# A change to a kernel

A Trainium2 kernel in raw Bass. Each change is traced through the code before it is run; then its result is given, and at the end why.

## The inputs

From the reference program:

~~~python
kernel_name = 'mk_gnn_resnorm_d1_gnn_r64_1f30db'
_drawn_inputs = setup_inputs
def setup_inputs(seed: int=0):
    np.random.seed(seed)
    _w = jnp.asarray
    def _rec_inputs():
        import jax
        import jax.numpy as jnp
        _gk = jax.random.key(seed)
        x = -0.0002117 + 1 * jax.random.normal(jax.random.fold_in(_gk, 1), (100000, 256), jnp.float32)
        src = jax.random.randint(jax.random.fold_in(_gk, 2), (25000,), 0, 100000, jnp.int32)
        dst = jnp.minimum((100000 * jax.random.uniform(jax.random.fold_in(_gk, 3), (25000,)) ** 2.0).astype(jnp.int32), 99999)
        _o = jnp.argsort(dst, stable=True)
        src = src[_o]
        dst = dst[_o]
        edge_weight = 3.40706e-05 + 0.0312496 * jax.random.normal(jax.random.fold_in(_gk, 12), (25000,), jnp.float32)
        return (x, src, dst, edge_weight)
    x, src, dst, edge_weight = _rec_inputs()
    def _L0_gnn_setup():
        import jax, jax.numpy as jnp
        import numpy as np
        N = 100000
        E = 50000
        C_IN = 256
        C_OUT = 256
        CONV_ORDER = 3
        key = jax.random.key(seed)
        k1, k2, k3, k4, k5 = jax.random.split(key, 5)
        x = jax.random.normal(k1, (N, C_IN), dtype=jnp.float32)
        edge_row = jax.random.randint(k2, (E,), 0, N, dtype=jnp.int32)
        edge_col = jax.random.randint(k3, (E,), 0, N, dtype=jnp.int32)
        edge_val = jax.random.normal(k4, (E,), dtype=jnp.float32) * (1.0 / 32.0)
        fan_in, fan_out = (C_IN, C_OUT)
        bound = 1.414 * np.sqrt(6.0 / (fan_in + fan_out))
        weight = jax.random.uniform(k5, (C_IN, C_OUT, 1 + CONV_ORDER), dtype=jnp.float32, minval=-bound, maxval=bound)
        return {'x': x, 'edge_row': edge_row, 'edge_col': edge_col, 'edge_val': edge_val, 'weight': weight}
    _L0_gnn_all = _L0_gnn_setup()
    _L0_gnn_in = {k: v for k, v in _L0_gnn_all.items() if k in ('weight',)}
    del _L0_gnn_all
    return {'x': x, 'src': src, 'dst': dst, 'edge_weight': edge_weight, 'L0_gnn_weight': _L0_gnn_in['weight']}
def setup_inputs(seed=0):
    import zlib
    import numpy as np
    out = dict(_drawn_inputs(seed))
    spreads = {}
    factors = {'edge_weight': 4.415}
    for name, (base, spread) in spreads.items():
        noise = np.random.default_rng([zlib.crc32(name.encode()), seed]).standard_normal(out[name].shape)
        drawn = base * np.exp(spread * noise) if base else spread * noise
        out[name] = jnp.asarray(drawn.astype(out[name].dtype))
    for name, factor in factors.items():
        out[name] = (out[name] * factor).astype(out[name].dtype)
    return out
~~~

## The kernel

This version passes the check below. Parts that the changes do not touch are left out, as marked.

~~~python
from contextlib import ExitStack
import concourse.bass as bass
from concourse import mybir
P = 128
F32 = mybir.dt.float32
F16 = mybir.dt.float16
BF16 = mybir.dt.bfloat16
I32 = mybir.dt.int32
ALU = mybir.AluOpType
ACT = mybir.ActivationFunctionType
EPS = 1e-5
UNROLL = 4
NOWHERE = 1 << 20
def step_done(eng, sems, it, j, back=0, by=1):
    times = it + (j - back) // len(sems) + 1
    if isinstance(times, int) and times <= 0:
        return
    eng.wait_ge(sems[(j - back) % len(sems)], times * by)
def gnn_program(nc, x, row, col, value, weight, out):
    N, C = x.shape
    E = row.shape[0]
    CO = weight.shape[1]
    HOPS = weight.shape[2] - 1
    KC = C // P
    TILES = -(-E // (P * UNROLL)) * UNROLL
    E_PAD = TILES * P
    STEPS = 2 * TILES
    ITS = STEPS // UNROLL
    PH = TILES // UNROLL
    ROWS = 2 * P
    DENSE = N // ROWS
    TAIL = N - DENSE * ROWS
    TAIL_P = TAIL // 2
    META = TILES + UNROLL
    NT = -(-N // P)
    EROWS = TILES // 2
    LO = 256
    HI = N // LO + 2
# ... lines 39 to 47 stand in the diff
    place_of = nc.dram_tensor("place_of", (NT * P, 1), I32, kind="Internal").ap()
    h2_cols = nc.dram_tensor("h2_cols", (E_PAD, C), F32, kind="Internal").ap()
    by_lo = nc.dram_tensor("by_lo", (E_PAD, REC), I32, kind="Internal").ap()
    by_row = nc.dram_tensor("by_row", (E_PAD, REC), I32, kind="Internal").ap()
    row_line = nc.dram_tensor("row_line", (E_PAD,), F32, kind="Internal").ap()
    with ExitStack() as ctx:
        def sb(name, shape, dt=F32):
            return ctx.enter_context(nc.sbuf_tensor(name, shape, dt))
        def sem(name):
            return ctx.enter_context(nc.semaphore(name))
        def sems(name, n=UNROLL):
            return [sem(f"{name}{i}") for i in range(n)]
        ident = sb("ident", [P, P])
        w_raw = sb("w_raw", [P, KC, CO * (HOPS + 1)])
        w_sb = sb("w_sb", [P, HOPS + 1, KC, CO])
        eps = sb("eps", [P, 1])
# ... lines 64 to 95 stand in the diff
        a_idx = sb("a_idx", [P, UNROLL, 3], I32)
        q_src = sb("q_src", [P, UNROLL], I32)
        q_got = sb("q_got", [P, UNROLL], I32)
# ... lines 99 to 110 stand in the diff
        mv = sb("mv", [P, 2, 2, 2])
        std = sb("std", [P, 2, 2])
        rstd = sb("rstd", [P, 2, 2])
# ... lines 114 to 120 left out
        ps_x = [ctx.enter_context(nc.psum_tensor(f"ps_x{i}", [P, 4, P], F32)) for i in range(2)]
        ps_y = [ctx.enter_context(nc.psum_tensor(f"ps_y{i}", [P, 2, CO], F32)) for i in range(2)]
        ps_h = [ctx.enter_context(nc.psum_tensor(f"ps_h{i}", [P, 4, P], F32)) for i in range(2)]
        ps_r = [ctx.enter_context(nc.psum_tensor(f"ps_r{i}", [P, 4, P], F32)) for i in range(2)]
        pads_set = sem("pads_set")
        edges_in = sem("edges_in")
        w_in = sem("w_in")
# ... lines 128 to 140 stand in the diff
        line_out = sem("line_out")
        table_out = sem("table_out")
        shifted = sem("shifted")
# ... lines 144 to 147 left out
        meta_ready = sem("meta_ready")
# ... lines 149 to 160 left out
        stats_ready = sems("stats_ready", 2)
# ... lines 162 to 184 left out
        def dense_nodes(d):
            return P if not isinstance(d, int) or d < DENSE else TAIL_P if d == DENSE else 0
# ... lines 187 to 192 left out
        def _(sp):
            sp.wait_ge(pads_set, 1)
            full = E // TILES
            for tile, a in ((row_in, row), (col_in, col), (val_in, value)):
                sp.dma_start(tile[0:full, :], a[0:full * TILES].rearrange("(p t) -> p t", t=TILES)
                             ).then_inc(edges_in, 16)
                sp.dma_start(tile[full:full + 1, 0:E - full * TILES],
                             a[full * TILES:E].rearrange("(o n) -> o n", o=1)).then_inc(edges_in, 16)
# ... lines 201 to 203 left out
            sp.dma_start(place_of.rearrange("(p t) o -> p (t o)", p=P), nowhere[:]).then_inc(table_out, 16)
            def dense(dit, jd):
                d = dit * 2 + jd
                fixed = isinstance(d, int)
                slot = (jd + 1) % 2
                if (not fixed or d + 1 <= DENSE) and not (fixed and d == 0):
                    step_done(sp, x_turned, dit, jd, 1)
                    if fixed and d + 1 == DENSE:
                        sp.dma_start(x_in[0:TAIL_P, slot], tail_of(x)).then_inc(x_landed[slot], 16)
                    else:
                        sp.dma_start(x_in[:, slot], dense_rows(x, d + 1)).then_inc(x_landed[slot], 16)
                if not fixed or d > 0:
                    step_done(sp, y_ready, dit, jd, 1)
                    if fixed and d - 1 == DENSE:
                        sp.dma_start(tail_of(out), y_out[0:TAIL_P, slot]).then_inc(y_stored[slot], 16)
                    else:
# ... lines 220 to 234 stand in the diff
            sp.dma_start(next_r[0:EROWS - 1], by_row[1:1 + (EROWS - 1) * 2 * P, :].rearrange(
                "(r n) w -> r n w", n=2 * P)).then_inc(records_in, 16)
            sp.dma_start(next_r[EROWS - 1:EROWS, 0:2 * P - 1], by_row[1 + (EROWS - 1) * 2 * P:E_PAD, :].rearrange(
                "(o n) w -> o n w", o=1)).then_inc(records_in, 16)
# ... lines 239 to 254 stand in the diff
                slot = (j - 1) % UNROLL
                if hop:
                    step_done(sp, h_row_ready, it, j, 1)
                    if hop == 1:
                        sp.dma_start(h1_rows[bass.ds((t - 1) * P, P), :], h_row[:, slot]).then_inc(h_stored[slot], 16)
                    else:
                        at = (t - 1 - TILES) * P
                        sp.dma_start(h2_rows[bass.ds(at, P), :], h_row[:, slot]).then_inc(h_stored[slot], 16)
                        sp.dma_start(h2_cols[bass.ds(at, P), :], hT[:, slot].rearrange("p k n -> p (k n)")
                                     ).then_inc(hT_stored[slot], 16)
            for j in range(UNROLL):
# ... lines 266 to 272 stand in the diff
                for j in range(UNROLL):
                    step(it, j, 1)
            for j in range(UNROLL):
# ... lines 276 to 287 stand in the diff
            sp.dma_start(h2_cols[E_PAD - P:E_PAD, :], hT[:, last].rearrange("p k n -> p (k n)")
                         ).then_inc(hT_stored[last], 16)
            for j in range(UNROLL):
                sp.wait_ge(h_stored[j], 16 * ITS)
                sp.wait_ge(hT_stored[j], 16 * PH)
            for jd in range(2):
                sp.wait_ge(x_turned[jd], (DENSE - jd) // 2 + 1)
                sp.wait_ge(y_summed[jd], (DENSE - jd) // 2 + 1)
            def load_h(i, slot):
                sp.dma_start(h1_in[:, slot], h1_rows[bass.ds(i * P, P), :]).then_inc(c_h_landed[slot], 16)
# ... lines 298 to 312 left out
            for j in range(UNROLL):
                sp.wait_ge(c_stored[j], 16 * PH)
        @block.gpsimd
        def _(pool):
            nc.gpsimd.memset(ident[:], 0.0)
            nc.gpsimd.memset(ones[:], 1.0).then_inc(consts_set, 1)
            nc.gpsimd.iota(counter_i[:], pattern=[[1, HI]], base=0, channel_multiplier=0).then_inc(counter_set, 1)
# ... lines 320 to 328 left out
            def go():
                pool.sem_inc(pool_goes, 1)
            def gather(dst_ap, rows, idx, limit, landed):
                nc.gpsimd.indirect_dma_start(
                    dst_ap, None, rows[:, :], bass.IndirectOffsetOnAxis(ap=idx, axis=0),
                    bounds_check=limit, oob_is_err=False).then_inc(landed, 16)
            def scatter(rows, idx, limit, src_ap, landed):
                nc.gpsimd.indirect_dma_start(
# ... lines 337 to 344 stand in the diff
                    for j in range(UNROLL):
                        sort(it, j, rows)
            pool.wait_ge(table_out, 16)
            def hop1(it, j):
                step_done(pool, h_summed, it, j, UNROLL)
                step_done(pool, staged, it, j)
                go()
# ... lines 352 to 358 left out
            for j in range(UNROLL):
                pool.wait_ge(t_landed[j], 16 * PH)
# ... lines 361 to 366 left out
            for j in range(UNROLL):
                pool.wait_ge(h_stored[j], 16 * PH)
# ... lines 369 to 382 left out
            for j in range(2):
                pool.wait_ge(y_stored[j], 16 * ((DENSE - j) // 2 + 1))
# ... lines 385 to 407 left out
        def _(pe):
            pe.wait_ge(setup_done, 2)
            pe.wait_ge(consts_set, 3)
            def turn_x(dit, jd):
                n = dense_nodes(dit * 2 + jd)
                if not n:
                    return
                step_done(pe, x_landed, dit, jd, by=16)
                step_done(pe, xT_ready, dit, jd, 2)
                for r in range(2):
                    for k in range(KC):
                        last = nc.tensor.transpose(ps_x[jd][:, 2 * r + k, 0:n],
                                                   x_in[0:n, jd, r, k * P:(k + 1) * P], ident[0:n, 0:n])
                last.then_inc(x_turned[jd], 1)
            def sum_y(dit, jd):
                n = dense_nodes(dit * 2 + jd)
                if not n:
                    return
                step_done(pe, xT_ready, dit, jd)
                step_done(pe, y_ready, dit, jd, 2)
                for r in range(2):
                    for k in range(KC):
                        last = nc.tensor.matmul(ps_y[jd][0:n, r], xT[:, jd, r, k, 0:n],
                                                w_sb[:, 0, k], start=(k == 0), stop=(k == KC - 1))
                last.then_inc(y_summed[jd], 1)
            def dense(dit):
                for jd in range(2):
                    sum_y(dit, jd)
# ... lines 436 to 461 stand in the diff
                for n, a in enumerate((col_r, tidx_r, row_r, val_r)):
                    last = nc.tensor.transpose(ps_r[half][:, n, 0:EROWS], a[:, half * P:(half + 1) * P],
                                               ident[0:EROWS, 0:EROWS])
            last.then_inc(meta_turned, 1)
            pe.wait_ge(meta_ready, 1)
            def turn_h(it, j):
# ... lines 468 to 470 left out
                for k in range(KC):
                    last = nc.tensor.transpose(ps_r[b][:, k], hT[:, (j - 1) % UNROLL, k], ident[:])
                last.then_inc(h_turned[(j - 1) % UNROLL], 1)
            def sum_h(it, j):
                step_done(pe, g_landed, it, j, by=16)
                step_done(pe, s_built, it, j)
                step_done(pe, hT_ready, it, j, 2)
                for k in range(KC):
# ... lines 479 to 501 stand in the diff
            step_done(pe, y_ready, DITS - 2, 1)
            for j in (UNROLL - 2, UNROLL - 1):
                step_done(pe, h_row_ready, ITS - 1, j)
            def turn_all(it, j):
                step_done(pe, c_x_landed, it - ITS, j, by=16)
                step_done(pe, c_h_landed, it - ITS, j, by=2 * 16)
                step_done(pe, h_row_ready, it, j, 2)
                for k in range(KC):
                    cols = slice(k * P, (k + 1) * P)
                    nc.tensor.transpose(ps_x[j % 2][:, k], x_dst[:, j, cols], ident[:])
                    last = nc.tensor.transpose(ps_x[j % 2][:, KC + k], h1_in[:, j, cols], ident[:])
                last.then_inc(h_turned[j], 1)
            def sum_all(it, j):
# ... lines 515 to 520 left out
                for n, lhsT in enumerate(operands):
                    last = nc.tensor.matmul(ps_y[b][:, 0], lhsT, w_sb[:, n // KC, n % KC],
                                            start=(n == 0), stop=(n == len(operands) - 1))
                last.then_inc(c_y_summed[slot], 1)
# ... lines 525 to 536 left out
        def _(act):
# ... lines 538 to 551 left out
            def norm(dit, jd):
# ... lines 553 to 557 left out
                for r in range(2):
                    last = nc.scalar.activation(y_out[0:n, jd, r], ps_y[jd][0:n, r], ACT.Identity,
                                                bias=nmr[0:n, jd, r:r + 1], scale=rstd[0:n, jd, r:r + 1])
                last.then_inc(y_ready[jd], 1)
            def dense(dit):
                for jd in range(2):
                    put_xT(dit + (jd + 1) // 2, (jd + 1) % 2)
                    deviation(dit, jd)
                    norm(dit, jd)
# ... lines 567 to 574 stand in the diff
                step_done(act, h_stored, it, j, 1 + UNROLL, by=16)
# ... lines 576 to 582 stand in the diff
                    deviation(dit, jd)
                else:
                    put_xT(dit + (jd + 1) // 2, (jd + 1) % 2)
                    put_h_row(it, j)
# ... lines 587 to 598 stand in the diff
                step_done(act, c_y_summed, it - ITS, j, UNROLL)
                nc.scalar.activation(cT[:, j], ps_x[j % 2][:], ACT.Copy).then_inc(h_row_ready[j], 1)
# ... lines 601 to 609 left out
            for jd in range(2):
                act.wait_ge(y_stored[jd], 16 * ((DENSE - jd) // 2 + 1))
# ... lines 612 to 621 left out
        def _(dve):
            nc.vector.memset(row_in[:], PAD_ROW)
            nc.vector.memset(col_in[:], 0)
            nc.vector.memset(val_in[:], 0.0)
            nc.vector.memset(nowhere[:], NOWHERE).then_inc(pads_set, 1)
# ... lines 627 to 632 stand in the diff
            dve.wait_ge(counter_set, 1)
            nc.vector.tensor_copy(counter[:], counter_i[:])
            nc.vector.tensor_copy(counter_h[:], counter_i[:]).then_inc(counter_set, 1)
            dve.wait_ge(edges_in, 6 * 16)
            dve.wait_ge(meta_cleared, 1)
            nc.vector.tensor_copy(rec[:, :, 0], row_in[:])
            nc.vector.tensor_copy(rec[:, :, 1], col_in[:])
            nc.vector.tensor_copy(rec[:, :, 2].bitcast(F32), val_in[:]).then_inc(digits_set, 1)
# ... lines 641 to 646 left out
            for k in range(KC):
                block_k = w_sb[:, 0, k, k * P:(k + 1) * P]
                last = nc.vector.tensor_tensor(block_k, block_k, ident[:], ALU.add)
            last.then_inc(setup_done, 1)
            dve.wait_ge(counter_set, 2)
            dve.wait_ge(digits_set, 1)
            def digits(n):
                if n == 0:
                    nc.vector.tensor_scalar(digit_i[:], rec[:, :, 0], LO - 1, None, ALU.bitwise_and
                                            ).then_inc(digits_set, 1)
                else:
# ... lines 658 to 673 stand in the diff
                total = ps_h[1].rearrange("p k n -> p (k n)")[:, 0:width]
                lower = ps_r[1].rearrange("p k n -> p (k n)")[:, 0:width]
                nc.vector.tensor_tensor_scan(upto[:, 0:width], ones_w[:, 0:width], total, 0.0,
                                             ALU.mult, ALU.add).then_inc(upto_set, 1)
                dve.wait_ge(upto_set, 3 * n + 1)
                nc.vector.tensor_tensor(upto[:, 0:width], upto[:, 0:width], total, ALU.subtract).then_inc(upto_set, 1)
# ... lines 680 to 699 stand in the diff
                    return
                step_done(dve, y_summed, dit, jd)
# ... lines 702 to 708 stand in the diff
                    return
# ... lines 710 to 749 stand in the diff
            nc.vector.tensor_copy(row_r[:], rec_r[:, :, 0]).then_inc(cols_f, 1)
            nc.vector.tensor_copy(col_r[:], rec_r[:, :, 1])
            nc.vector.tensor_copy(val_r[:], rec_r[:, :, 2].bitcast(F32))
            nc.vector.tensor_tensor(last_r[:], rec_r[:, :, 0], next_r[:, :, 0], ALU.not_equal).then_inc(shifted, 1)
            dve.wait_ge(shifted, 1)
            nc.vector.scalar_tensor_tensor(tidx_r[:], row_r[:], float(-NOWHERE), last_r[:],
                                           ALU.add, ALU.mult).then_inc(shifted, 1)
            dve.wait_ge(shifted, 2)
            nc.vector.tensor_scalar(tidx_r[:], tidx_r[:], float(NOWHERE), None, ALU.add).then_inc(cols_f, 1)
# ... lines 759 to 761 left out
            for half in range(2):
# ... lines 763 to 766 left out
                last = nc.vector.tensor_copy(v_col[:, tiles], ps_r[half][:, 3, 0:EROWS])
            last.then_inc(meta_ready, 1)
            dve.wait_ge(meta_ready, 1)
            def stage(it, j):
                step_done(dve, g_landed, it, j, UNROLL, by=16)
                step_done(dve, t_landed, it, j, UNROLL, by=16)
                nc.vector.tensor_copy(a_idx[:, j], meta[:, bass.ds(it * UNROLL + j, 1), 0:3].rearrange(
                    "p o n -> p (o n)")).then_inc(staged[j], 1)
            def ask_later(i, j):
                nc.vector.tensor_copy(q_src[:, j:j + 1], meta[:, bass.ds(i, 1), 0]).then_inc(q_used[j], 1)
            def use_place(it, j):
                i = it * UNROLL + (j - TILES)
                step_done(dve, q_landed, it - PH, j, by=16)
                nc.vector.scalar_tensor_tensor(v_col[:, bass.ds(i + TILES, 1)], q_got[:, j:j + 1], float(E_PAD),
                                               v_col[:, bass.ds(i, 1)], ALU.is_lt, ALU.mult)
                nc.vector.tensor_copy(h_idx[:, j:j + 1], q_got[:, j:j + 1])
                nc.vector.tensor_copy(meta[:, bass.ds(i, 1), 3], q_got[:, j:j + 1])
                ask_later(i + UNROLL, j)
            def build(it, j, hop):
                i = it * UNROLL + (j - (hop - 1) * TILES)
                if hop == 1:
                    step_done(dve, row_landed, it, j // 2, by=16)
                if hop == 2:
                    step_done(dve, q_used, it - PH + 1, j)
                nc.vector.tensor_scalar(S[:, j], row_b[:, bass.ds(i * P + 1, P)], r_col[:, bass.ds(i, 1)],
                                        v_col[:, bass.ds(i + (TILES if hop > 1 else 0), 1)],
                                        ALU.is_equal, ALU.mult)
                nc.vector.tensor_scalar(same[:, j], row_b[:, bass.ds(i * P + 1, P)], row_b[:, bass.ds(i * P, 1)],
                                        None, ALU.is_equal).then_inc(s_built[j], 1)
            def carry(it, j):
# ... lines 797 to 799 left out
                for k in range(KC):
                    last = nc.vector.scalar_tensor_tensor(
                        hT[:, j, k], same[:, j], hT[:, (j - 1) % UNROLL, k, P - 1:P], ps_h[j % 2][:, k],
                        ALU.mult, ALU.add)
# ... lines 804 to 852 stand in the diff
                nc.vector.tensor_copy(c_idx[:, j], meta[:, bass.ds(it * UNROLL + (j - STEPS), 1), 1:4].rearrange(
                    "p o n -> p (o n)")).then_inc(c_staged[j], 1)
            def c_measure(it, j):
# ... lines 856 to 858 left out
                step_done(dve, c_stored, it - ITS, j, 1 + UNROLL, by=16)
# ... lines 860 to 862 left out
            def c_factors(it, j):
# ... lines 864 to 867 left out
                nc.vector.scalar_tensor_tensor(nmr[:, b, 0:1], mv[:, b, 0, 0:1], -1.0, rstd[:, b, 0:1],
                                               ALU.mult, ALU.mult).then_inc(c_nmr_ready[slot], 1)
# ... lines 870 to 878 left out
            for j in range(UNROLL):
                dve.wait_ge(q_used[j], PH + 1)
                dve.wait_ge(hT_stored[j], 16 * PH)
# ... lines 882 to 894 left out
def kernel(**inputs):
# ... lines 896 to 905 left out
    shape = inputs['x'].shape
# ... lines 907 to 910 left out
~~~

## The check

Each version is built for the chip and then run in the instruction-level simulator with its race detector on. The run must end, and the outputs must be finite and agree with the reference within bounds. A version can fail by a data race, a semaphore race, a deadlock, NaN or inf, wrong values, a read of memory that it has not written, or a refusal by the build. The simulator fills memory that was never written with NaN and refuses most reads of bytes that still belong to an earlier tile.

## Change 1, to the kernel above

~~~diff
--- before.py
+++ after.py
@@ -39,9 +39,11 @@
     PAD_ROW = (HI - 1) * LO
     REC = 4
     FITS = ITS + PH
-    DITS = 2 * ITS
+    KITS = (PH - 1) // 2
+    SDITS = 2 * (KITS + PH)
+    DITS = SDITS + PH + 1
     assert C == 2 * P and CO == 2 * P and HOPS == 3 and TILES % UNROLL == 0
-    assert 2 * (DITS - 1) <= DENSE < 2 * DITS - 1 and TAIL % 2 == 0 and 0 < TAIL_P <= P
+    assert PH % 2 == 1 and DENSE == 2 * (DITS - 1) and TAIL % 2 == 0 and 0 < TAIL_P <= P
     assert N <= PAD_ROW < NOWHERE and LO <= 512 and HI <= 512
     h1_rows = nc.dram_tensor("h1_rows", (E_PAD, C), F32, kind="Internal").ap()
     h2_rows = nc.dram_tensor("h2_rows", (E_PAD, C), F32, kind="Internal").ap()
@@ -64,32 +66,44 @@
         ident_b = sb("ident_b", [P, P], BF16)
         ones = sb("ones", [P, P])
         below = sb("below", [P, P])
-        counter_i = sb("counter_i", [P, HI], I32)
-        counter = sb("counter", [P, HI])
-        counter_h = sb("counter_h", [P, HI], F16)
-        row_in = sb("row_in", [P, TILES], I32)
-        col_in = sb("col_in", [P, TILES], I32)
-        val_in = sb("val_in", [P, TILES])
-        rec = sb("rec", [P, TILES, REC], I32)
-        digit_i = sb("digit_i", [P, TILES], I32)
-        digit = sb("digit", [P, TILES])
-        hot = sb("hot", [P, UNROLL, HI], BF16)
-        counts = sb("counts", [P, HI])
-        upto = sb("upto", [P, HI])
-        ones_w = sb("ones_w", [P, HI])
-        place = sb("place", [P, HI])
-        picked = sb("picked", [P, HI])
+        row_b = sb("row_b", [P, 1 + E_PAD])
+        taken = [1 + E_PAD]
+        def early(shape, dt=F32):
+            each = 4 // mybir.dt.size(dt)
+            n = shape[1] * (shape[2] if len(shape) > 2 else 1)
+            taken[0] -= -(-n // each)
+            a = row_b[0:shape[0], taken[0]:taken[0] + -(-n // each)]
+            if dt != F32:
+                a = a.bitcast(dt)
+            return a.rearrange("p (a b) -> p a b", b=shape[2]) if len(shape) > 2 else a
+        counter_i = early([P, HI], I32)
+        counter = early([P, HI])
+        counter_h = early([P, HI], F16)
+        row_in = early([P, TILES], I32)
+        col_in = early([P, TILES], I32)
+        val_in = early([P, TILES])
+        rec = early([P, TILES, REC], I32)
+        digit_i = early([P, TILES], I32)
+        digit = early([P, 2 * TILES])
+        hot = early([P, 2 * UNROLL, HI], BF16)
+        counts = early([P, HI])
+        upto = early([P, HI])
+        ones_w = early([P, HI])
+        place = early([P, HI])
+        picked = early([P, UNROLL, HI])
+        matched = early([P, UNROLL, TILES])
+        rec_r = early([EROWS, 2 * P, REC], I32)
+        next_r = early([EROWS, 2 * P, REC], I32)
+        val_r = early([EROWS, 2 * P])
+        col_r = early([EROWS, 2 * P])
+        row_r = early([EROWS, 2 * P])
+        last_r = early([EROWS, 2 * P])
+        tidx_r = early([EROWS, 2 * P])
+        nowhere = early([P, NT], I32)
         place_f = sb("place_f", [P, UNROLL])
+        rank_f = sb("rank_f", [P, UNROLL])
         rec_idx = sb("rec_idx", [P, UNROLL], I32)
         rec_out = sb("rec_out", [P, UNROLL, REC], I32)
-        rec_r = sb("rec_r", [EROWS, 2 * P, REC], I32)
-        next_r = sb("next_r", [EROWS, 2 * P, REC], I32)
-        val_r = sb("val_r", [EROWS, 2 * P])
-        col_r = sb("col_r", [EROWS, 2 * P])
-        row_r = sb("row_r", [EROWS, 2 * P])
-        last_r = sb("last_r", [EROWS, 2 * P])
-        tidx_r = sb("tidx_r", [EROWS, 2 * P])
-        nowhere = sb("nowhere", [P, NT], I32)
         meta = sb("meta", [P, META, 4], I32)
         r_col = sb("r_col", [P, TILES])
         v_col = sb("v_col", [P, STEPS])
@@ -99,12 +113,12 @@
         h_idx = sb("h_idx", [P, UNROLL], I32)
         c_idx = sb("c_idx", [P, UNROLL, 3], I32)
         o_idx = sb("o_idx", [P, UNROLL], I32)
-        row_b = sb("row_b", [P, 1 + E_PAD])
         gath = sb("gath", [P, UNROLL, C])
         S = sb("S", [P, UNROLL, P])
         same = sb("same", [P, UNROLL, P])
         hT = sb("hT", [P, UNROLL, KC, P])
         h_row = sb("h_row", [P, UNROLL, C])
+        wait_pad = sb("wait_pad", [P, 1])
         x_in = sb("x_in", [P, 2, 2, C])
         xT = sb("xT", [P, 2, 2, KC, P])
         stats = sb("stats", [P, 2, 2, 6])
@@ -128,13 +142,13 @@
         consts_set = sem("consts_set")
         counter_set = sem("counter_set")
         digits_set = sem("digits_set")
-        hot_built = sems("hot_built")
-        hot_used = sems("hot_used")
+        hot_built = sems("hot_built", 2)
+        hot_used = sems("hot_used", 2)
         counts_read = sem("counts_read")
         based = sem("based")
         upto_set = sem("upto_set")
-        place_moved = sems("place_moved")
-        rec_staged = sems("rec_staged")
+        places_picked = sems("places_picked", 2)
+        rec_staged = sems("rec_staged", 2)
         rec_landed = sems("rec_landed")
         records_in = sem("records_in")
         cols_f = sem("cols_f")
@@ -220,15 +234,15 @@
                         sp.dma_start(dense_rows(out, d - 1), y_out[:, slot]).then_inc(y_stored[slot], 16)
             dense(0, 0)
             dense(0, 1)
-            with sp.Fori(1, PH) as it:
-                dense(it, 0)
-                dense(it, 1)
+            with sp.Fori(1, KITS + PH) as dit:
+                dense(dit, 0)
+                dense(dit, 1)
             for j in range(UNROLL):
                 sp.wait_ge(rec_landed[j], 16 * PH)
             sp.dma_start(rec[:], by_lo.rearrange("(p t) w -> p t w", t=TILES)).then_inc(records_in, 16)
-            with sp.Fori(PH, ITS) as it:
-                dense(it, 0)
-                dense(it, 1)
+            with sp.Fori(KITS + PH, SDITS) as dit:
+                dense(dit, 0)
+                dense(dit, 1)
             for j in range(UNROLL):
                 sp.wait_ge(rec_landed[j], 16 * ITS)
             sp.dma_start(rec_r[:], by_row.rearrange("(r n) w -> r n w", n=2 * P)).then_inc(records_in, 16)
@@ -239,16 +253,18 @@
             sp.wait_ge(cols_f, 1)
             sp.dma_start(row_line.rearrange("(r n) -> r n", n=2 * P), row_r[:]).then_inc(line_out, 16)
             sp.wait_ge(line_out, 16)
+            sp.wait_ge(meta_ready, 1)
             def load_rows(pair, half):
                 sp.dma_start(row_b[:, bass.ds(1 + pair * 2 * P, 2 * P)],
                              row_line[bass.ds(pair * 2 * P, 2 * P)].rearrange("(o n) -> o n", o=1).broadcast_to((P, 2 * P))
                              ).then_inc(row_landed[half], 16)
             load_rows(0, 0)
             load_rows(1, 1)
-            def step(it, j, hop, rows_too=True):
+            def step(it, j, hop, rows_too=True, with_dense=True):
                 t = it * UNROLL + j
                 if j % 2 == 0:
-                    dense(it + ITS, j // 2)
+                    if with_dense:
+                        dense(it + SDITS, j // 2)
                     if hop == 1 and rows_too:
                         step_done(sp, row_landed, it, j // 2, by=16)
                         load_rows(it * 2 + j // 2 + 2, j // 2)
@@ -266,7 +282,7 @@
                 if j:
                     step(0, j, 1)
                 else:
-                    dense(ITS, 0)
+                    dense(SDITS, 0)
                     step_done(sp, row_landed, 0, 0, by=16)
                     load_rows(2, 0)
             with sp.Fori(1, PH - 1) as it:
@@ -276,12 +292,9 @@
                 step(PH - 1, j, 1, False)
             for j in range(UNROLL):
                 step(PH, j, 2 if j else 1, False)
-            with sp.Fori(PH + 1, ITS - 2) as it:
-                for j in range(UNROLL):
-                    step(it, j, 2)
-            for it in (ITS - 2, ITS - 1):
-                for j in range(UNROLL):
-                    step(it, j, 2)
+            with sp.Fori(PH + 1, ITS) as it:
+                for j in range(UNROLL):
+                    step(it, j, 2, with_dense=False)
             last = UNROLL - 1
             step_done(sp, h_row_ready, ITS - 1, last)
             sp.dma_start(h2_rows[E_PAD - P:E_PAD, :], h_row[:, last]).then_inc(h_stored[last], 16)
@@ -337,8 +350,9 @@
                     rows[:, :], bass.IndirectOffsetOnAxis(ap=idx, axis=0), src_ap, None,
                     bounds_check=limit, oob_is_err=False).then_inc(landed, 16)
             def sort(it, j, rows):
-                step_done(pool, rec_staged, it, j)
-                go()
+                if j % 2 == 0:
+                    pool.wait_ge(rec_staged[j // 2], it + 1)
+                    go()
                 scatter(rows, rec_idx[:, j:j + 1], limit_places, rec_out[:, j], rec_landed[j])
             for first, rows in ((0, by_lo), (PH, by_row)):
                 with pool.Fori(first, first + PH) as it:
@@ -436,26 +450,36 @@
                     turn_x(dit + (jd + 1) // 2, (jd + 1) % 2)
             def wide(bank, width):
                 return bank.rearrange("p k n -> p (k n)")[:, 0:width]
-            def count(it, j, width, first):
-                step_done(pe, hot_built, it, j)
-                nc.tensor.matmul(wide(ps_h[0], width), ident_b[:], hot[:, j, 0:width],
-                                 start=first and j == 0, stop=True, skip_group_check=True
-                                 ).then_inc(hot_used[j], 1)
+            def count(half, times, width, first=False):
+                pe.wait_ge(hot_built[half], times)
+                for j in range(UNROLL):
+                    last = nc.tensor.matmul(wide(ps_h[0], width), ident_b[:], hot[:, half * UNROLL + j, 0:width],
+                                            start=first and j == 0, stop=True, skip_group_check=True)
+                last.then_inc(hot_used[half], 1)
             for n, width in ((0, LO), (1, HI)):
-                for j in range(UNROLL):
-                    count(n * PH, j, width, True)
-                with pe.Fori(n * PH + 1, (n + 1) * PH) as it:
-                    for j in range(UNROLL):
-                        count(it, j, width, False)
+                count(0, n * (KITS + 1) + 1, width, first=True)
+                if n == 0:
+                    turn_x(0, 0)
+                    count(1, 1, width)
+                    sum_y(0, 0)
+                    turn_x(0, 1)
+                    count(0, 2, width)
+                    sum_y(0, 1)
+                    turn_x(1, 0)
+                with pe.Fori(n == 0, KITS) as g:
+                    dit = g + n * (KITS + PH)
+                    count(1, g + n * KITS + 1, width)
+                    sum_y(dit, 0)
+                    turn_x(dit, 1)
+                    count(0, g + n * (KITS + 1) + 2, width)
+                    sum_y(dit, 1)
+                    turn_x(dit + 1, 0)
                 pe.wait_ge(counts_read, n + 1)
                 nc.tensor.matmul(wide(ps_h[1], width), ones[:], counts[:, 0:width], start=True, stop=True)
                 nc.tensor.matmul(wide(ps_r[1], width), below[:], counts[:, 0:width],
                                  start=True, stop=True).then_inc(based, 1)
-                if n == 0:
-                    turn_x(0, 0)
-                    dense(0)
-                with pe.Fori(n * PH + (n == 0), (n + 1) * PH) as it:
-                    dense(it)
+                with pe.Fori(n * (KITS + PH) + KITS, (n + 1) * (KITS + PH)) as dit:
+                    dense(dit)
             pe.wait_ge(cols_f, 2)
             pe.wait_ge(upto_set, 6)
             for half in range(2):
@@ -479,23 +503,27 @@
                     last = nc.tensor.matmul(ps_h[j % 2][:, k], gath[:, j, k * P:(k + 1) * P], S[:, j],
                                             start=True, stop=True)
                 last.then_inc(h_summed[j], 1)
-            def step(it, j, behind=True):
-                dit, jd = it + ITS, j // 2
-                if j % 2 == 0:
-                    sum_y(dit, jd)
-                else:
-                    turn_x(dit + (jd + 1) // 2, (jd + 1) % 2)
+            def step(it, j, behind=True, with_dense=True):
+                dit, jd = it + SDITS, j // 2
+                if with_dense:
+                    if j % 2 == 0:
+                        sum_y(dit, jd)
+                    else:
+                        turn_x(dit + (jd + 1) // 2, (jd + 1) % 2)
                 if behind:
                     turn_h(it, j)
                 sum_h(it, j)
             for j in range(UNROLL):
                 step(0, j, j > 0)
-            with pe.Fori(1, ITS - 2) as it:
+            with pe.Fori(1, PH - 1) as it:
                 for j in range(UNROLL):
                     step(it, j)
-            for it in (ITS - 2, ITS - 1):
+            for it in (PH - 1, PH):
                 for j in range(UNROLL):
                     step(it, j)
+            with pe.Fori(PH + 1, ITS) as it:
+                for j in range(UNROLL):
+                    step(it, j, with_dense=False)
             turn_h(ITS, 0)
             step_done(pe, xT_ready, DITS - 1, 0)
             step_done(pe, y_ready, DITS - 1, 0)
@@ -567,8 +595,8 @@
             act.wait_ge(setup_done, 2)
             put_xT(0, 0)
             dense(0)
-            with act.Fori(1, ITS) as it:
-                dense(it)
+            with act.Fori(1, SDITS) as dit:
+                dense(dit)
             def put_h_row(it, j):
                 slot = (j - 1) % UNROLL
                 step_done(act, h_turned, it, j, 1)
@@ -576,7 +604,7 @@
                 nc.scalar.activation(h_row[:, slot], ps_r[(j - 1) % 2][:, 0:KC].rearrange("p k n -> p (k n)"),
                                      ACT.Copy).then_inc(h_row_ready[slot], 1)
             def step(it, j, behind=True):
-                dit, jd = it + ITS, j // 2
+                dit, jd = it + SDITS, j // 2
                 if j % 2 == 0:
                     if behind:
                         put_h_row(it, j)
@@ -587,12 +615,15 @@
                     norm(dit, jd)
             for j in range(UNROLL):
                 step(0, j, j > 0)
-            with act.Fori(1, ITS - 2) as it:
+            with act.Fori(1, PH - 1) as it:
                 for j in range(UNROLL):
                     step(it, j)
-            for it in (ITS - 2, ITS - 1):
+            for it in (PH - 1, PH):
                 for j in range(UNROLL):
                     step(it, j)
+            with act.Fori(PH + 1, ITS) as it:
+                for j in range(UNROLL):
+                    put_h_row(it, j)
             put_h_row(ITS, 0)
             def put_cT(it, j):
                 step_done(act, h_turned, it, j)
@@ -627,6 +658,7 @@
             nc.vector.memset(eps[:], EPS)
             nc.vector.memset(ones_w[:], 1.0)
             nc.vector.memset(row_b[:, 0:1], -2.0)
+            nc.vector.memset(digit[:, 0:TILES], -1.0)
             nc.vector.memset(rec[:], 0)
             nc.vector.memset(next_r[:], PAD_ROW)
             nc.vector.memset(meta[:], 0).then_inc(meta_cleared, 1)
@@ -658,16 +690,17 @@
                     nc.vector.tensor_scalar(digit_i[:], rec[:, :, 0], LO.bit_length() - 1, None,
                                             ALU.logical_shift_right).then_inc(digits_set, 1)
                 dve.wait_ge(digits_set, 2 * n + 2)
-                nc.vector.tensor_copy(digit[:], digit_i[:]).then_inc(digits_set, 1)
+                nc.vector.tensor_copy(digit[:, TILES:2 * TILES], digit_i[:]).then_inc(digits_set, 1)
                 dve.wait_ge(digits_set, 2 * n + 3)
-            def one_hot(it, n, j, width):
-                step_done(dve, hot_used, it, j, UNROLL)
-                nc.vector.tensor_scalar(hot[:, j, 0:width], counter_h[:, 0:width],
-                                        digit[:, bass.ds(it * UNROLL + (j - n * TILES), 1)], None,
-                                        ALU.is_equal).then_inc(hot_built[j], 1)
+            def one_hots(group, n, half, width):
+                for j in range(UNROLL):
+                    last = nc.vector.tensor_scalar(hot[:, half * UNROLL + j, 0:width], counter_h[:, 0:width],
+                                                   digit[:, bass.ds(group * UNROLL + (j + TILES), 1)], None,
+                                                   ALU.is_equal)
+                last.then_inc(hot_built[half], 1)
             def first_places(n, width):
-                for j in range(UNROLL):
-                    dve.wait_ge(hot_used[j], (n + 1) * PH)
+                dve.wait_ge(hot_used[0], (n + 1) * (KITS + 1))
+                dve.wait_ge(hot_used[1], (n + 1) * KITS)
                 nc.vector.tensor_copy(counts[:, 0:width], ps_h[0].rearrange("p k n -> p (k n)")[:, 0:width]
                                       ).then_inc(counts_read, 1)
                 dve.wait_ge(based, n + 1)
@@ -680,20 +713,6 @@
                 dve.wait_ge(upto_set, 3 * n + 2)
                 nc.vector.tensor_tensor(place[:, 0:width], upto[:, 0:width], lower, ALU.add).then_inc(upto_set, 1)
                 dve.wait_ge(upto_set, 3 * n + 3)
-            def sort(it, n, j, width):
-                t = it * UNROLL + (j - n * TILES)
-                d_t = digit[:, bass.ds(t, 1)]
-                step_done(dve, rec_landed, it, j, UNROLL, by=16)
-                step_done(dve, place_moved, it, j, 1)
-                nc.vector.scalar_tensor_tensor(picked[:, 0:width], counter[:, 0:width], d_t, place[:, 0:width],
-                                               ALU.is_equal, ALU.mult, accum_out=place_f[:, j:j + 1])
-                nc.vector.scalar_tensor_tensor(place[:, 0:width], counter[:, 0:width], d_t, place[:, 0:width],
-                                               ALU.is_equal, ALU.add).then_inc(place_moved[j], 1)
-                nc.vector.tensor_scalar(rec_out[:, j], rec[:, bass.ds(t, 1)].rearrange("p o w -> p (o w)"),
-                                        0, None, ALU.bitwise_or)
-            def hand_over(it, j):
-                step_done(dve, place_moved, it, j)
-                nc.vector.tensor_copy(rec_idx[:, j:j + 1], place_f[:, j:j + 1]).then_inc(rec_staged[j], 1)
             def measure(dit, jd):
                 n = dense_nodes(dit * 2 + jd)
                 if not n:
@@ -702,7 +721,6 @@
                 for r in range(2):
                     last = nc.vector.bn_stats(stats[0:n, jd, r], ps_y[jd][0:n, r])
                 last.then_inc(stats_ready[jd], 1)
-                step_done(dve, stats_ready, dit, jd)
             def mean_variance(dit, jd):
                 n = dense_nodes(dit * 2 + jd)
                 if not n:
@@ -710,40 +728,80 @@
                 for r in range(2):
                     last = nc.vector.bn_aggr(mv[0:n, jd, r], stats[0:n, jd, r])
                 last.then_inc(mv_ready[jd], 1)
+            def stats_done(dit, jd):
+                if dense_nodes(dit * 2 + jd):
+                    step_done(dve, stats_ready, dit, jd)
             def factors(dit, jd):
                 n = dense_nodes(dit * 2 + jd)
                 if not n:
                     return
                 step_done(dve, std_ready, dit, jd)
                 nc.vector.reciprocal(rstd[0:n, jd], std[0:n, jd]).then_inc(rstd_ready[jd], 1)
+            def mean_factor(dit, jd):
+                n = dense_nodes(dit * 2 + jd)
+                if not n:
+                    return
                 step_done(dve, rstd_ready, dit, jd)
                 nc.vector.scalar_tensor_tensor(nmr[0:n, jd], mv[0:n, jd, :, 0], -1.0, rstd[0:n, jd],
                                                ALU.mult, ALU.mult).then_inc(nmr_ready[jd], 1)
-            def sort_four(it, n, width):
-                for j in range(UNROLL):
-                    sort(it, n, j, width)
-                    if j % 2 == 0:
-                        measure(it, j // 2)
-                    hand_over(it, j)
-                    if j % 2 == 0:
-                        mean_variance(it, j // 2)
-                    else:
-                        factors(it, j // 2)
+            def sort_pair(it, n, half, width, dit):
+                t0 = it * UNROLL + (2 * half - n * TILES)
+                slots = slice(2 * half, 2 * half + 2)
+                measure(dit, half)
+                for u in range(2):
+                    nc.vector.tensor_scalar(matched[:, 2 * half + u], digit[:, bass.ds(t0 + u, TILES)],
+                                            digit[:, bass.ds(t0 + (u + TILES), 1)], None,
+                                            ALU.is_equal, ALU.add,
+                                            accum_out=rank_f[:, 2 * half + u:2 * half + u + 1])
+                for j in range(2 * half, 2 * half + 2):
+                    step_done(dve, rec_landed, it, j, UNROLL, by=16)
+                stats_done(dit, half)
+                nc.vector.tensor_scalar(rec_out[:, slots].rearrange("p t w -> p (t w)"),
+                                        rec[:, bass.ds(t0, 2)].rearrange("p t w -> p (t w)"),
+                                        0, None, ALU.bitwise_or)
+                mean_variance(dit, half)
+                for u in range(2):
+                    last = nc.vector.scalar_tensor_tensor(
+                        picked[:, 2 * half + u, 0:width], counter[:, 0:width], digit[:, bass.ds(t0 + (u + TILES), 1)],
+                        place[:, 0:width], ALU.is_equal, ALU.mult,
+                        accum_out=place_f[:, 2 * half + u:2 * half + u + 1])
+                last.then_inc(places_picked[half], 1)
+                factors(dit, half)
+                dve.wait_ge(places_picked[half], it + 1)
+                nc.vector.tensor_tensor(rec_idx[:, slots], place_f[:, slots], rank_f[:, slots], ALU.add
+                                        ).then_inc(rec_staged[half], 1)
+                mean_factor(dit, half)
+            def count_eight(g, n, width, more=True):
+                dit = g + n * (KITS + PH)
+                for half in range(2):
+                    measure(dit, half)
+                    if half == 0:
+                        dve.wait_ge(hot_used[0], g + n * (KITS + 1) + 1)
+                        one_hots(g * 2 + 2, n, 0, width)
+                    elif more:
+                        dve.wait_ge(hot_used[1], g + n * KITS + 1)
+                        one_hots(g * 2 + 3, n, 1, width)
+                    stats_done(dit, half)
+                    nc.vector.memset(wait_pad[:], 0.0)
+                    mean_variance(dit, half)
+                    factors(dit, half)
+                    mean_factor(dit, half)
             for n, width in ((0, LO), (1, HI)):
                 if n:
                     dve.wait_ge(records_in, 16)
                 digits(n)
-                if n == 0:
-                    for j in range(UNROLL):
-                        one_hot(0, n, j, width)
-                with dve.Fori(n * PH + (n == 0), (n + 1) * PH) as it:
-                    for j in range(UNROLL):
-                        one_hot(it, n, j, width)
+                if n:
+                    dve.wait_ge(hot_used[0], KITS + 1)
+                    dve.wait_ge(hot_used[1], KITS)
+                for half in range(2):
+                    one_hots(half, n, half, width)
+                with dve.Fori(0, KITS - 1) as g:
+                    count_eight(g, n, width)
+                count_eight(KITS - 1, n, width, False)
                 first_places(n, width)
-                if n == 0:
-                    sort_four(0, n, width)
-                with dve.Fori(n * PH + (n == 0), (n + 1) * PH) as it:
-                    sort_four(it, n, width)
+                with dve.Fori(n * PH, (n + 1) * PH) as it:
+                    for half in range(2):
+                        sort_pair(it, n, half, width, it + (n + 1) * KITS)
             nc.vector.memset(hT[:], 0.0)
             nc.vector.memset(x_dst[:], 0.0).then_inc(meta_cleared, 1)
             dve.wait_ge(records_in, 4 * 16)
@@ -804,49 +862,53 @@
                 last.then_inc(hT_ready[j], 1)
             def next_of(it, j, ahead):
                 return it + (j + ahead) // UNROLL, (j + ahead) % UNROLL
-            def step(it, j, hop, stages=True, builds=True):
-                dit, jd = it + ITS, j // 2
-                if hop == 1:
-                    stage(*next_of(it, j, 3))
-                    if builds:
-                        build(*next_of(it, j, 1), 1)
-                else:
-                    if stages:
-                        use_place(*next_of(it, j, 3))
-                    if builds:
-                        build(*next_of(it, j, 1), 2)
-                if j % 2 == 0:
-                    measure(dit, jd)
+            def step(it, j, hop, stages=True, builds=True, with_dense=True):
+                dit, jd = it + SDITS, j // 2
                 step_done(dve, h_turned, it, j, UNROLL)
                 if hop == 2 and not (isinstance(it, int) and it == PH):
                     step_done(dve, hT_stored, it - PH, j, UNROLL, by=16)
                 carry(it, j)
-                if j % 2 == 0:
-                    mean_variance(dit, jd)
-                else:
+                if with_dense and j % 2 == 0:
+                    measure(dit, jd)
+                if hop == 1:
+                    stage(*next_of(it, j, 3))
+                elif stages:
+                    use_place(*next_of(it, j, 3))
+                if with_dense and j % 2 == 1:
                     factors(dit, jd)
+                if builds:
+                    build(*next_of(it, j, 2), hop)
+                if with_dense:
+                    if j % 2 == 0:
+                        stats_done(dit, jd)
+                        nc.vector.memset(wait_pad[:], 0.0)
+                        mean_variance(dit, jd)
+                    else:
+                        mean_factor(dit, jd)
             for j in range(UNROLL - 1):
                 stage(0, j)
-            build(0, 0, 1)
+            for j in range(2):
+                build(0, j, 1)
             for j in range(UNROLL):
                 step(0, j, 1)
             with dve.Fori(1, PH - 1) as it:
                 for j in range(UNROLL):
                     step(it, j, 1)
             for j in range(UNROLL):
-                step(PH - 1, j, 1, builds=j < UNROLL - 1)
+                step(PH - 1, j, 1, builds=j < UNROLL - 2)
             for j in range(UNROLL):
                 ask_later(j, j)
             for j in range(UNROLL - 1):
                 use_place(PH, j)
-            build(PH, 0, 2)
+            for j in range(2):
+                build(PH, j, 2)
             for j in range(UNROLL):
                 step(PH, j, 2)
             with dve.Fori(PH + 1, ITS - 1) as it:
                 for j in range(UNROLL):
-                    step(it, j, 2)
-            for j in range(UNROLL):
-                step(ITS - 1, j, 2, j == 0, j < UNROLL - 1)
+                    step(it, j, 2, with_dense=False)
+            for j in range(UNROLL):
+                step(ITS - 1, j, 2, j == 0, j < UNROLL - 2, with_dense=False)
             def c_stage(it, j):
                 step_done(dve, c_x_landed, it - ITS, j, UNROLL, by=16)
                 step_done(dve, g_landed, it, j, UNROLL, by=16)
~~~

### Trace

1. Hunks, in order.
   - Constants: KITS, SDITS and DITS, with new asserts.
   - SBUF: twenty-odd sort-time buffers become `early(...)` views at the tail of `row_b`. `digit` doubles, `hot` has 8 slots, and `matched`, `rank_f`, `wait_pad` are new.
   - Semaphores: `hot_built`, `hot_used`, `rec_staged` become pairs, `places_picked` is new and `place_moved` goes.
   - SP: new dense ranges, a wait on `meta_ready`, and no dense work after it = PH.
   - Pool: one wait and one `go()` per two scatters.
   - PE: counting interleaved with dense work, `ps_h[0]` against `ps_x`/`ps_y`.
   - ACT: new ranges and a tail of `put_h_row` only.
   - DVE: `one_hots`, `sort_pair`, `count_eight`, split statistics helpers, `carry` first in a step, `build` two tiles ahead.

2. Constants. TILES = 196, E_PAD = 25088, PH = 49, ITS = 98, DENSE = 390, TAIL_P = 80, EROWS = 98, NT = 782, HI = 392. So KITS = 24, SDITS = 146, DITS = 196. 49 is odd and 390 = 2*195, so the asserts hold.

3. Do the views fit in `row_b`, 25089 words?
   - `counter_i` to `val_in`: 392+392+196+3*196 = 1568.
   - `rec` 784, `digit_i` 196, `digit` 392, `hot` 3136/2 = 1568, giving 4508.
   - Four of 392 give 6076; `picked` 1568, `matched` 784, giving 8428.
   - `rec_r` and `next_r` 2048, five `_r` arrays 1280, `nowhere` 782, giving 12538.
   
   The lowest view starts at word 12551. The views are disjoint and word-aligned, and `row_b[:, 0:1]` is outside them. SBUF use falls.

4. Can `load_rows` overwrite a live view? Pairs 0 and 1 cover words 1 to 512. SP first passes `sp.wait_ge(line_out, 16)` (row_r read out) and `sp.wait_ge(meta_ready, 1)`. `meta_ready` follows DVE's last copy from the PE transposes of the `_r` arrays. Reads of `hot` and `counts` ended at `hot_used` and `based`, which DVE waited for. `nowhere` is read by a DMA that SP never waits for. It occupies words from 12551 up, first touched by pair 49, at it = 23, j = 2. By then SP has waited for `h_row_ready`, which descends from gathers issued after `pool.wait_ge(table_out, 16)`. That chain orders it.

5. Count phase, semaphores. There are 49 groups: half 0 takes 0,2..48 (25), half 1 takes 1,3..47 (24).
   - PE, n = 0: `count(0, 1)`, `count(1, 1)`, `count(0, 2)`, then g = 1..23 waits `hot_built[1]` >= 2..24 and `hot_built[0]` >= 3..25.
   - PE, n = 1: first >= 26, then g = 0..23 waits 25..48 and 27..50.
   - DVE: groups 0 and 1 up front; g = 0..22 builds 2g+2 and 2g+3; g = 23 builds 48 only. 25 and 24 per pass.
   
   Before rewriting half 0 DVE waits `hot_used[0]` >= g + 25n + 1, the count of the previous use. `first_places` waits 25/24, then 50/48. All match.

6. Does the interleave deadlock? DVE's `measure(0, 0)` precedes group 2. PE reaches `sum_y(0, 0)` after only `count(0,1)` and `count(1,1)`, already built. ACT's `put_xT(0,1)` needs `turn_x(0,1)`, which PE issues before `count(0,2)`. DVE builds group 2 before `factors(0,0)`. Then `sum_y(0,1)` and `turn_x(1,0)` release ACT, and `measure(0,1)` and group 3 follow. At g = 23, `sum_y(23,1)` follows `count(0,25)`, whose hots precede `measure(23,1)`. No cycle.

7. Does interleaving spoil the accumulation in `ps_h[0]`? `start=first and j == 0` occurs once per pass. The Trainium skill's PSUM page says `first_mm` clears bits only of its own bank; the dense work writes `ps_x` and `ps_y`. The second pass starts after `hot_built[0]` = 26, which DVE gives after reading the counts.

8. Dense coverage on DVE: 0..23 counting, 24..72 sorting, 73..96, then 97..145 from `it + 48`, then it + 146 = 146..195. PE's `dense` ranges are 24..72 and 97..145. At it = PH, d = 390 is the tail, on 80 partitions, and 391 gives 0 nodes. SP loads the tail at d = 389 and stores it at d = 391, needing `y_ready[0]` >= 196, which ACT's step (PH, 1) gives. SP stops for `rec_landed` at dit 73, after x block 146 was requested, so `turn_x(73,0)` is served.

9. Sort values. For record t the window `digit[t : t+196]` of the doubled array holds -1 for the pad part and digits 0..t-1 of the same partition; the scalar is `digit[t+196]`. At t = 0 the rank is 0; at t = 195 the window ends at 390, excluding itself. Base place plus rank equals the old incremented place. The -1 half is memset before `meta_cleared` and not rewritten during the sort. `tensor_scalar` with no second scalar takes `ALU.add` as the accumulator's reduction; that reading of the builder is unseen and carries some risk.

10. Ordering in `sort_pair`. `rec_out` and `rec_idx` are rewritten after `rec_landed` of both slots at the previous trip (16*it). `place_f` and `rank_f` are read after `places_picked[half]` >= it+1, incremented by the last pick. This wait is one of the cures that the VectorE page gives for same-engine read-after-write. Pool waits `rec_staged` >= it+1, covering both scatters. The readers of `pool_goes`, if any, are left out.

11. `build` two ahead writes S slot (t+2)%4, last used by tile t-2. It runs after `carry(t)`, which takes `ps_h` from tile t's sums; the exact waits in `carry` are left out, but the summing must be complete for that read, and PE matmuls complete in order. `same` is read by DVE itself, in `carry(t-2)`, and its order is left to the omitted waits in `carry`. Hop 1 ends with (PH-1, 2) and (PH-1, 3) at j = 0, 1; hop 2 primes (PH,0), (PH,1) after `use_place` of 0..2. `build(PH,2)` waits `q_used` >= 2, supplied. The last builds are (97,2), (97,3).

12. Are rows loaded in time? DVE step (it,0) builds (it,2), pair 2it+1, loaded in SP step (it-1,2). That step's `dense` waits for the norm of step (it-1,1), reached earlier. Step (it,2) builds pair 2it+2, loaded in SP step (it,0), whose `y_ready` comes from step (it-1,3). No cycle. `use_place` and `stage` after `carry(t)` serve t+3, which `carry(t)` does not need.

13. Split statistics: `stats_done` stands before each `mean_variance`, and `mean_factor` waits `rstd_ready`. Factors overwrite `rstd` only after `std_ready`, behind ACT's previous norm. `wait_pad` is never read. The loop start `n == 0` is a Python bool, usable as an integer.

14. Weighing. No printed line yields a fault. The riskiest new access is the row load over the early views, closed by `sp.wait_ge(meta_ready, 1)` and, for `nowhere`, by the `table_out` chain. Residual risk is the accumulator form and the omitted `carry` and `pool_goes` lines. The forecast is a pass.

Verdict before the run: it passes the check (chance of passing: 79 in 100).

### Result

The version passed the check.

## Why change 1 passed

A near version failed with a data race:

~~~text
RaceCondition: Single-core race (core 0)
WRITE(row_b) without proper synchronization with prior op WRITE(row_b) which is DVE instruction #561, but this WRITE is only synchronized with DVE instructions through #558.
Prior Instruction I-1975 : DVE TensorScalarPtr out=[dt.float32@row_b_set+18425:[[25089, 128], [1, 196]], dt.float32@rank_f_set:[[4, 128], [1, 1]]] in=[dt.float32@row_b_set:R[DVE_tmp_1982][[25089, 128], [1, 196]], dt.float32@row_b_set:R[DVE_tmp_1988][[25089, 128], [1, 1]]] op0=AluOpType.is_equal reverse0=False op1=AluOpType.add reverse1=False apply_transpose=False is_tensor_scalar_addr=False is_scalar_tensor_tensor=False is_tensor_tensor_scan=False negate_second_output=False 
[cut]
~~~

From that version to this one:

~~~diff
--- before.py
+++ after.py
@@ -91,6 +91,6 @@
         ones_w = early([P, HI])
         place = early([P, HI])
-        picked = early([P, HI])
-        matched = early([P, TILES])
+        picked = early([P, UNROLL, HI])
+        matched = early([P, UNROLL, TILES])
         rec_r = early([EROWS, 2 * P, REC], I32)
         next_r = early([EROWS, 2 * P, REC], I32)
@@ -235,5 +235,5 @@
             dense(0, 0)
             dense(0, 1)
-            with sp.Fori(1, KITS + PH - 1) as dit:
+            with sp.Fori(1, KITS + PH) as dit:
                 dense(dit, 0)
                 dense(dit, 1)
@@ -241,5 +241,5 @@
                 sp.wait_ge(rec_landed[j], 16 * PH)
             sp.dma_start(rec[:], by_lo.rearrange("(p t) w -> p t w", t=TILES)).then_inc(records_in, 16)
-            with sp.Fori(KITS + PH - 1, SDITS) as dit:
+            with sp.Fori(KITS + PH, SDITS) as dit:
                 dense(dit, 0)
                 dense(dit, 1)
@@ -750,5 +750,5 @@
                 measure(dit, half)
                 for u in range(2):
-                    nc.vector.tensor_scalar(matched[:], digit[:, bass.ds(t0 + u, TILES)],
+                    nc.vector.tensor_scalar(matched[:, 2 * half + u], digit[:, bass.ds(t0 + u, TILES)],
                                             digit[:, bass.ds(t0 + (u + TILES), 1)], None,
                                             ALU.is_equal, ALU.add,
@@ -763,5 +763,5 @@
                 for u in range(2):
                     last = nc.vector.scalar_tensor_tensor(
-                        picked[:, 0:width], counter[:, 0:width], digit[:, bass.ds(t0 + (u + TILES), 1)],
+                        picked[:, 2 * half + u, 0:width], counter[:, 0:width], digit[:, bass.ds(t0 + (u + TILES), 1)],
                         place[:, 0:width], ALU.is_equal, ALU.mult,
                         accum_out=place_f[:, 2 * half + u:2 * half + u + 1])
~~~

The easiest place to break is the scratch output of `sort_pair`. Each pair issues two `tensor_scalar` writes of the matches with no wait between them, then two picks, also unseparated. Here every write has its own region: `matched[:, 2 * half + u]` and `picked[:, 2 * half + u, 0:width]`. A region is rewritten only on the next trip, after `dve.wait_ge(places_picked[half], it + 1)`. The last pick raises that semaphore, and it follows both match writes on VectorE's queue.

The near version wrote `matched[:]` and `picked[:, 0:width]` for both values of `u`. Its message names a TensorScalarPtr write of 196 words at `row_b_set+18425`. With one-slot buffers the early views down to `matched` take 6076 + 392 + 196 = 6664 words, and 25089 - 6664 = 18425, so the prior write is to `matched`. The second write is cut off; likely it is the `u` = 1 write, synchronized only through #558, short of #561. The prior write's accumulator output starts at slot 0 of `rank_f`, so it is the `u` = 0 write of half 0, and the next printed write to `matched[:]` is the one for `u` = 1. The diff also moves SP's stop for `rec_landed` from after dit = 71 to after dit = 72. That is a separate fault from this race: with the earlier stop, x block 145 is not yet requested when `measure(72, 1)` in the last sort pair of the first pass needs it, and SP waits for that pair's records.

The deciding rule follows from the message read with the printed lines: for the checker, two VectorE instructions that write the same bytes need a wait or an explicit drain between them, even if nobody reads the bytes. The VectorE page measures only same-engine read-after-write. It says nothing of this write pair.

On a chip. No chip run of this version is shown, and a pass in the simulator leaves that open.

The trace in hindsight. The forecast was right, but its deciding risk was missed. Step 10 found `places_picked[half] >= it+1` yet applied it only to "`place_f` and `rank_f`"; the unread outputs `matched` and `picked` were only sized, in step 3, as 784 and 1568 words. Those sizes are what separate the four slots.

No step of the trace is found false. The recount agrees: 12551 as lowest word, pair 49 at it = 23, 25 and 24 hot groups, dense trips through 195.

The pass settles for the checker the accumulator form of step 9 and the bool loop start of step 13. Steps 10 and 11 leaned on left-out lines for `pool_goes` and `carry`; step 9 leaned on a guess about the builder.

To carry over. When VectorE instructions are regrouped under one wait, check every output, including throwaway elementwise results beside an `accum_out`: each needs its own bytes between waits, and the shared wait must stand before a slot is reused.
